# A change to a kernel

A Trainium2 kernel in raw Bass. Each change is traced through the code before it is run; then its result is given, and at the end why.

## The inputs

From the reference program:

~~~python
kernel_name = 'mk_adj_preln_d1_adj_r2_5dbf74'
_drawn_inputs = setup_inputs
def setup_inputs(seed: int=0):
    np.random.seed(seed)
    _w = jnp.asarray
    def _rec_inputs():
        import jax
        import jax.numpy as jnp
        _gk = jax.random.key(seed)
        x = 7.22e-05 + 1 * jax.random.normal(jax.random.fold_in(_gk, 1), (32, 256, 256), jnp.float32)
        _a = jax.random.bernoulli(jax.random.fold_in(_gk, 2), 0.0625, (256, 256))
        _a = jnp.logical_or(_a, jnp.swapaxes(_a, -1, -2))
        _a = jnp.logical_or(_a, jnp.eye(256, dtype=bool))
        _af = _a.astype(jnp.float32)
        _af = _af * jax.random.uniform(jax.random.fold_in(_gk, 3), (256, 256), jnp.float32, 0.05, 0.00390622)
        adj = _af
        return (x, adj)
    x, adj = _rec_inputs()
    def _L0_gnn_setup():
        import jax, jax.numpy as jnp
        import numpy as np
        B, N, D, T = (64, 128, 256, 3)
        def _lin(v, W, b):
            return jnp.einsum('...i,oi->...o', v, W) + b
        key = jax.random.key(seed)
        ks = jax.random.split(key, 12)
        s2 = 1.0 / np.sqrt(2 * D)
        s1 = 1.0 / np.sqrt(D)
        return {'x': jax.random.normal(ks[0], (B, N, D), jnp.float32), 'in_mat': jax.random.uniform(ks[1], (N, N), jnp.float32) / N, 'out_mat': jax.random.uniform(ks[2], (N, N), jnp.float32) / N, 'w3_w': jax.random.normal(ks[3], (D, 2 * D), jnp.float32) * s2, 'w3_b': jnp.zeros((D,), jnp.float32), 'u3_w': jax.random.normal(ks[4], (D, D), jnp.float32) * s1, 'u3_b': jnp.zeros((D,), jnp.float32), 'w4_w': jax.random.normal(ks[5], (D, 2 * D), jnp.float32) * s2, 'w4_b': jnp.zeros((D,), jnp.float32), 'w5_w': jax.random.normal(ks[6], (D, 2 * D), jnp.float32) * s2, 'w5_b': jnp.zeros((D,), jnp.float32), 'u5_w': jax.random.normal(ks[7], (D, D), jnp.float32) * s1, 'u5_b': jnp.zeros((D,), jnp.float32)}
    _L0_gnn_all = _L0_gnn_setup()
    _L0_gnn_in = {k: v for k, v in _L0_gnn_all.items() if k in ('w3_w', 'w3_b', 'u3_w', 'u3_b', 'w4_w', 'w4_b', 'w5_w', 'w5_b', 'u5_w', 'u5_b')}
    del _L0_gnn_all
    return {'x': x, 'adj': adj, 'L0_gnn_w3_w': _L0_gnn_in['w3_w'], 'L0_gnn_w3_b': _L0_gnn_in['w3_b'], 'L0_gnn_u3_w': _L0_gnn_in['u3_w'], 'L0_gnn_u3_b': _L0_gnn_in['u3_b'], 'L0_gnn_w4_w': _L0_gnn_in['w4_w'], 'L0_gnn_w4_b': _L0_gnn_in['w4_b'], 'L0_gnn_w5_w': _L0_gnn_in['w5_w'], 'L0_gnn_w5_b': _L0_gnn_in['w5_b'], 'L0_gnn_u5_w': _L0_gnn_in['u5_w'], 'L0_gnn_u5_b': _L0_gnn_in['u5_b']}
def setup_inputs(seed=0):
    import zlib
    import numpy as np
    out = dict(_drawn_inputs(seed))
    spreads = {'L0_gnn_w3_b': (0.0, 0.417),
     'L0_gnn_u3_b': (0.0, 0.345),
     'L0_gnn_w4_b': (0.0, 0.8),
     'L0_gnn_w5_b': (0.0, 0.1),
     'L0_gnn_u5_b': (0.0, 0.1)}
    factors = {}
    for name, (base, spread) in spreads.items():
        noise = np.random.default_rng([zlib.crc32(name.encode()), seed]).standard_normal(out[name].shape)
        drawn = base * np.exp(spread * noise) if base else spread * noise
        out[name] = jnp.asarray(drawn.astype(out[name].dtype))
    for name, factor in factors.items():
        out[name] = (out[name] * factor).astype(out[name].dtype)
    return out
~~~

## The kernel

This version passes the check below. Parts that the changes do not touch are left out, as marked.

~~~python
from contextlib import ExitStack
import concourse.bass as bass
from concourse import mybir
F32 = mybir.dt.float32
F32R = mybir.dt.float32r
ALU = mybir.AluOpType
ACT = mybir.ActivationFunctionType
P = 128
EPS = 1e-5
STEPS = 3
STREAMS = 2
QD = 4
QP = 32
def gated_graph_network(nc, x, adj, w3_w, w3_b, u3_w, u3_b, w4_w, w4_b, w5_w, w5_b, u5_w, u5_b, out):
    B, N, D = x.shape
    KC = D // P
    NC = N // P
    GB = 2
    COLS = GB * N
    RC = GB * NC
    GROUPS = B // GB
    ROUNDS = GROUPS // STREAMS
    TPR = STEPS * STREAMS
    RUN = RC * KC * QP
    TURN = 16
    SPILL = 16 * QD
    assert KC == 2 and NC == 2 and COLS == 512 and GROUPS % STREAMS == 0 and STREAMS == 2 and RUN == 256
    x_groups = x.rearrange("(g b) (c p) d -> g p b c d", b=GB, p=P)
# ... lines 29 to 31 left out
    with ExitStack() as ctx:
        def sb(name, shape, dt=F32):
            return ctx.enter_context(nc.sbuf_tensor(name, shape, dt))
        def sem(name):
            return ctx.enter_context(nc.semaphore(name))
        def per_stream(name, shape, dt=F32):
            return [sb(f"{name}{s}", shape, dt) for s in range(STREAMS)]
        MATS = ("adj", "u3", "w4", "w3", "w5", "u5")
# ... lines 40 to 45 stand in the diff
        identity = sb("identity", [P, P])
        bias_cols = sb("bias_cols", [P, 5, KC])
        gate_bias = sb("gate_bias", [P, 4, KC])
        table_warm = sb("table_warm", [P, 1])
# ... lines 50 to 55 stand in the diff
        mean_var = per_stream("mean_var", [P, RC, 2])
        var_eps = per_stream("var_eps", [P, RC])
        inv_std = per_stream("inv_std", [P, RC])
        mean_scaled = per_stream("mean_scaled", [P, RC])
        shift = per_stream("shift", [P, RC])
        h0_rows = per_stream("h0_rows", [P, RC, D])
# ... lines 62 to 65 left out
        nat_hi = per_stream("nat_hi", [P, RC, D], F32R)
        nat_lo = per_stream("nat_lo", [P, RC, D], F32R)
        h_t = per_stream("h_t", [P, KC, COLS])
        state_hi = per_stream("state_hi", [P, KC, COLS], F32R)
        state_lo = per_stream("state_lo", [P, KC, COLS], F32R)
        shared = sb("shared", [P, KC, COLS])
        z_gate = sb("z_gate", [P, KC, COLS])
        not_z = sb("not_z", [P, KC, COLS])
        kept_h = sb("kept_h", [P, KC, COLS])
        agg_hi = sb("agg_hi", [P, KC, COLS], F32R)
        agg_lo = sb("agg_lo", [P, KC, COLS], F32R)
        r_gate = sb("r_gate", [P, KC, COLS])
        rh_hi = sb("rh_hi", [P, KC, COLS], F32R)
        rh_lo = sb("rh_lo", [P, KC, COLS], F32R)
        cand = sb("cand", [P, KC, COLS])
        def bank_pair(name):
            return [ctx.enter_context(nc.psum_tensor(f"{name}{c}", [P, 512], F32)) for c in range(2)]
        agg_ps = bank_pair("agg_ps")
        z_ps = bank_pair("z_ps")
        r_ps = bank_pair("r_ps")
        cand_ps = bank_pair("cand_ps")
# ... lines 87 to 92 stand in the diff
        blank_set = sem("blank_set")
        identity_set = sem("identity_set")
        folded_sum = sem("folded_sum")
        mat_turned = sem("mat_turned")
# ... lines 97 to 102 stand in the diff
        ln_scale_done = sem("ln_scale_done")
        h0_done = sem("h0_done")
        h0_turned = sem("h0_turned")
        h0_t_saved = sem("h0_t_saved")
        h0_blocks_done = sem("h0_blocks_done")
        h0_landed = sem("h0_landed")
        out_done = sem("out_done")
        shared_mm = sem("shared_mm")
        agg_mm = sem("agg_mm")
        z_mm = sem("z_mm")
        r_mm = sem("r_mm")
        cand_mm = sem("cand_mm")
        turned_mm = sem("turned_mm")
        shared_saved = sem("shared_saved")
        agg_hi_done = sem("agg_hi_done")
        agg_lo_done = sem("agg_lo_done")
        z_done = sem("z_done")
        r_pre_done = sem("r_pre_done")
        r_done = sem("r_done")
        rh_done = sem("rh_done")
        rh_hi_done = sem("rh_hi_done")
        rh_lo_done = sem("rh_lo_done")
        cand_done = sem("cand_done")
        kept_done = sem("kept_done")
        z_cand_done = sem("z_cand_done")
# ... lines 128 to 132 left out
        state_hi_done = sem("state_hi_done")
        state_lo_done = sem("state_lo_done")
        nat_hi_done = sem("nat_hi_done")
        nat_lo_done = sem("nat_lo_done")
        def count(q, c):
            return 2 * q + (c + 1)
# ... lines 139 to 145 stand in the diff
                    slot(TPR * i + j, j, i, False, True)
            for j in range(STREAMS, TPR):
                slot(TPR * (ROUNDS - 1) + j, j, ROUNDS - 1, False, False)
        LAST = TPR * ROUNDS - 1
# ... lines 150 to 156 stand in the diff
            return h0_t[s][:].rearrange("p m (r k i) -> p k r m i", r=RC, k=KC)[:, c]
        def landed_rows(b):
            return h_rows[:].rearrange("p a (r f) -> p r a f", r=RC)[:, NC * b:NC * (b + 1)]
        def in_order(ap):
            return ap.rearrange("p r (a f) -> p r a f", a=QD)
        block = ctx.enter_context(nc.Block())
        @block.sync
        def _(sp):
            def load_x(g, s):
                sp.dma_start(x_in[s][:].rearrange("p (b c) d -> p b c d", b=GB),
                             x_groups[g]).then_inc(x_loaded[s], 16)
            def load_mat(m):
# ... lines 169 to 182 stand in the diff
                    sp.dma_start(h_scratch[:, :, a].rearrange("m i e -> i m e"),
                                 h_blocks[QP * a:QP * (a + 1)]).then_inc(h_spilled, 16)
                sp.wait_ge(h_spilled, SPILL * (p + 1))
                sp.dma_start(h_rows[:].rearrange("p a e -> p (a e)"),
                             h_scratch.rearrange("m i a e -> (m i) (a e)")).then_inc(h_landed, 16)
            def turn_first(u, s):
                sp.wait_ge(h0_blocks_done, KC * u)
                for m in range(QD):
                    sp.dma_start(h0_scratch[:, :, m].rearrange("a i e -> i a e"),
                                 h0_blocks[QP * m:QP * (m + 1)]).then_inc(h0_spilled, 16)
                sp.wait_ge(h0_spilled, SPILL * u)
                sp.dma_start(h0_t[s][:].rearrange("p m e -> p (m e)"),
# ... lines 195 to 200 stand in the diff
                sp.dma_start(x_out[s][:].rearrange("p (b c) d -> p b c d", b=GB),
                             x_groups[u]).then_inc(residual_loaded[s], 16)
            def store(u, s):
                sp.wait_ge(out_done, 2 * u + 2)
                sp.dma_start(out_groups[u], x_out[s][:].rearrange("p (b c) d -> p b c d", b=GB)
                             ).then_inc(stored[s], 16)
            def slot(q, j, i, first, more):
                back, back_t = place(j - 1)
                last_step = back_t == STEPS - 1
                if j == 2 and more:
                    for s in range(STREAMS):
# ... lines 212 to 225 stand in the diff
                sp.dma_start(out_groups[GROUPS - 1][:, b], x_out[1][:, NC * b:NC * (b + 1)]
                             ).then_inc(stored[1], 16)
            sp.wait_ge(stored[0], 16 * ROUNDS + 16)
            sp.wait_ge(stored[1], 16 * ROUNDS + 32)
        @block.gpsimd
        def _(pool):
            nc.gpsimd.memset(identity[:], 0.0).then_inc(consts_set, 1)
            nc.gpsimd.memset(eps_tile[:], EPS).then_inc(consts_set, 1)
            nc.gpsimd.memset(minus_half[:], -0.5).then_inc(consts_set, 1)
            nc.gpsimd.memset(minus_one[:], -1.0).then_inc(consts_set, 1)
# ... lines 236 to 265 stand in the diff
                ins.then_inc(h0_done, 1)
            def first_rows_hi(u, s):
                act.wait_ge(h0_done, u + 1)
                for b in range(GB):
                    part = slice(NC * b, NC * (b + 1))
                    nc.scalar.activation(nat_hi[s][:, part], h0_rows[s][:, part], ACT.Copy).then_inc(nat_hi_done, 1)
            def first_state_hi(s):
                for c in range(KC):
                    nc.scalar.activation(by_quadrant(state_hi[s][:, c]), first_state(s, c),
                                         ACT.Copy).then_inc(state_hi_done, 1)
            def update_cand(p):
                for c in range(KC):
# ... lines 278 to 318 stand in the diff
                    act.wait_ge(h_landed, TURN * q)
# ... lines 320 to 348 stand in the diff
        def _(dve):
            nc.vector.memset(table_warm[:], 0.0).then_inc(blank_set, 1)
            def layernorm_stats(s, loads):
                dve.wait_ge(x_loaded[s], 16 * loads)
                for rc in range(RC):
                    ins = nc.vector.bn_stats(stats[s][:, rc], x_in[s][:, rc])
                ins.then_inc(stats_done, 1)
            def layernorm_mean_var(s):
                for rc in range(RC):
                    ins = nc.vector.bn_aggr(mean_var[s][:, rc], stats[s][:, rc])
                ins.then_inc(mean_var_done, 1)
            def first_blocks(u, s):
                dve.wait_ge(h0_done, u + 1)
                for k in range(KC):
                    nc.vector.transpose(h0_blocks[:].rearrange("p a (r k i) -> p k r a i", r=RC, k=KC)[:, k],
                                        h0_rows[s][:].rearrange("p r (a j k) -> p k r a j", a=QD, k=KC)[:, k]
                                        ).then_inc(h0_blocks_done, 1)
            def first_rows_lo(q, s):
                for b in range(GB):
                    dve.wait_ge(nat_hi_done, count(q, b))
                    part = slice(NC * b, NC * (b + 1))
                    nc.vector.tensor_tensor(nat_lo[s][:, part], h0_rows[s][:, part],
                                            nat_hi[s][:, part].bitcast(F32), ALU.subtract).then_inc(nat_lo_done, 1)
            def first_state_lo(q, s):
                for c in range(KC):
                    dve.wait_ge(state_hi_done, count(q, c))
                    nc.vector.tensor_tensor(by_quadrant(state_lo[s][:, c]), first_state(s, c),
                                            by_quadrant(state_hi[s][:, c].bitcast(F32)),
                                            ALU.subtract).then_inc(state_lo_done, 1)
            def update(p, s):
                for c in range(KC):
                    dve.wait_ge(cand_done, count(p, c))
                    nc.vector.tensor_tensor(cand[:, c], z_gate[:, c], cand[:, c], ALU.mult).then_inc(z_cand_done, 1)
                    dve.wait_ge(kept_done, count(p, c))
                    dve.wait_ge(z_cand_done, count(p, c))
                    nc.vector.tensor_tensor(h_t[s][:, c], kept_h[:, c], cand[:, c], ALU.add).then_inc(h_done, 1)
            def blocks_of_h(p, s):
                for c in range(KC):
# ... lines 387 to 429 stand in the diff
                    first_rows_lo(q + 1, back)
                if not last_step:
                    for b in range(GB):
                        dve.wait_ge(nat_hi_done, count(q + 1, b))
# ... lines 434 to 443 stand in the diff
                    for b in range(GB):
                        mine = in_order(x_out[back][:, NC * b:NC * (b + 1)])
# ... lines 446 to 486 stand in the diff
            for b in range(GB):
                dve.wait_ge(turned_mm, b + 1)
                mine = x_out[1][:, NC * b:NC * (b + 1)].rearrange("p c (f k) -> p c k f", k=KC)
                nc.vector.tensor_tensor(mine, agg_ps[b][:].rearrange("p (c k f) -> p c k f", c=NC, k=KC), mine,
                                        ALU.add).then_inc(out_done, 1)
        @block.tensor
        def _(pe):
# ... lines 494 to 507 left out
            def waits(signal, q, o):
                return lambda k: pe.wait_ge(signal, count(q, k)) if o == 0 else None
            def wait_whole(signal, q, o):
                return lambda k: pe.wait_ge(signal, whole(q)) if o == 0 and k == 0 else None
            def aggregate(q, s):
                for d in range(KC):
                    cols_d = slice(P * d, P * (d + 1))
                    for b in range(GB):
# ... lines 516 to 522 left out
                        for c in range(NC):
                            rc = NC * b + c
                            mm = pe.matmul(dst, nat_lo[s][:, rc, cols_d], hi["adj"][:, c], start=False,
                                           stop=c == NC - 1)
                    mm.then_inc(agg_mm, 1)
            def close_cand(p):
# ... lines 529 to 567 stand in the diff
                    pe.wait_ge(folded_sum, folded.index(m) + 1)
                else:
                    pe.wait_ge(mat_loaded[m], 16)
                for k in range(2):
                    for o in range(2):
                        if m in on_state:
                            part = rows[m][:, o, 0:D].rearrange("p (f c) -> p c f", c=KC)[:, k]
                        else:
                            part = rows[m][:, o, P * k:P * (k + 1)]
# ... lines 577 to 595 stand in the diff
                pe.wait_ge(h_done, count(LAST, k))
                for b in range(GB):
                    for c in range(NC):
                        at = D * c + P * k
                        mm = pe.transpose(agg_ps[b][:, at:at + P],
                                          h_t[STREAMS - 1][:, k, N * b + P * c:N * b + P * (c + 1)], identity[:])
                    if k == KC - 1:
                        mm.then_inc(turned_mm, 1)
# ... lines 604 to 620 left out
~~~

## The check

Each version is built for the chip and then run in the instruction-level simulator with its race detector on. The run must end, and the outputs must be finite and agree with the reference within bounds. A version can fail by a data race, a semaphore race, a deadlock, NaN or inf, wrong values, a read of memory that it has not written, or a refusal by the build. The simulator fills memory that was never written with NaN and refuses most reads of bytes that still belong to an earlier tile.

## Change 1, to the kernel above

~~~diff
--- before.py
+++ after.py
@@ -40,6 +40,7 @@
         sources = {"adj": adj, "u3": u3_w, "w3": w3_w, "w4": w4_w, "w5": w5_w, "u5": u5_w}
         folded = ("w4", "w3", "w5")
         on_state = ("u3", "u5")
+        WARM_TURNS = 12
         rows = {m: sb(f"rows_{m}", [P, 2, sources[m].shape[1]]) for m in MATS}
         hi = {m: sb(f"{m}_hi", [P, 2, 256], F32R) for m in MATS}
         lo = {m: sb(f"{m}_lo", [P, 2, 256], F32R) for m in MATS}
@@ -50,6 +51,7 @@
         eps_tile = sb("eps_tile", [P, RC])
         minus_half = sb("minus_half", [P, RC])
         minus_one = sb("minus_one", [P, RC])
+        centred = sb("centred", [P, RC, D])
         x_in = per_stream("x_in", [P, RC, D])
         x_out = per_stream("x_out", [P, RC, D])
         stats = per_stream("stats", [P, RC, 6])
@@ -87,6 +89,7 @@
         mat_loaded = {m: sem(f"{m}_loaded") for m in MATS}
         bias_loaded = sem("bias_loaded")
         x_loaded = [sem(f"x_loaded{s}") for s in range(STREAMS)]
+        first_x_loaded = [sem(f"first_x_loaded{b}") for b in range(GB)]
         residual_loaded = [sem(f"residual_loaded{s}") for s in range(STREAMS)]
         stored = [sem(f"stored{s}") for s in range(STREAMS)]
         consts_set = sem("consts_set")
@@ -97,6 +100,13 @@
         mat_hi_set = sem("mat_hi_set")
         mat_lo_set = sem("mat_lo_set")
         bias_set = sem("bias_set")
+        first_stats_done = sem("first_stats_done")
+        first_mean_var_done = sem("first_mean_var_done")
+        first_var_eps_done = sem("first_var_eps_done")
+        first_inv_std_done = sem("first_inv_std_done")
+        first_scale_done = sem("first_scale_done")
+        first_nat_hi_done = sem("first_nat_hi_done")
+        centred_done = sem("centred_done")
         stats_done = sem("stats_done")
         mean_var_done = sem("mean_var_done")
         ln_chain = sem("ln_chain")
@@ -139,7 +149,6 @@
         def whole(q):
             return q + 1
         def run_slots(slot, engine):
-            slot(0, 0, -1, True, True)
             slot(1, 1, 0, False, True)
             with nc.Fori(0, ROUNDS - 1, engines=(engine.engine,), hint_back_edge=True) as i:
                 for j in range(STREAMS, TPR + STREAMS):
@@ -150,7 +159,7 @@
         def place(j):
             return j % STREAMS, (j // STREAMS) % STEPS
         def prep_bank(n):
-            return (*z_ps, *r_ps, *cand_ps)[n]
+            return (*z_ps, *r_ps, *agg_ps)[n]
         def by_quadrant(ap):
             return ap.rearrange("p (r m i) -> p r m i", r=RC, m=QD)
         def first_state(s, c):
@@ -169,14 +178,13 @@
                 sp.dma_start(rows[m][:], sources[m].rearrange("(p c) k -> p c k", c=2)).then_inc(mat_loaded[m], 16)
             for s in range(STREAMS):
                 sp.sem_inc(stored[s], 16)
-            load_x(0, 0)
-            load_mat("u3")
+            for b in range(GB):
+                sp.dma_start(x_in[0][:, NC * b:NC * (b + 1)], x_groups[0][:, b]).then_inc(first_x_loaded[b], 16)
+            load_mat("w4")
+            load_x(1, 1)
             load_mat("w3")
             for n, b in enumerate((w3_b, u3_b, w4_b, w5_b, u5_b)):
                 sp.dma_start(bias_cols[:, n], b.rearrange("(p c) -> p c", c=KC)).then_inc(bias_loaded, 16)
-            load_x(1, 1)
-            load_mat("w5")
-            load_mat("u5")
             def turn_rows(p):
                 sp.wait_ge(h_blocks_done, count(p, KC - 1))
                 for a in range(QD):
@@ -195,6 +203,7 @@
                              h0_scratch.rearrange("a i m e -> (a i) (m e)")).then_inc(h0_landed, 16)
             def refill(u, s):
                 sp.wait_ge(h0_done, u - 1)
+                sp.wait_ge(nat_hi_done, GB)
                 load_x(u, s)
             def load_residual(u, s, i):
                 sp.wait_ge(stored[s], 16 * i + 16)
@@ -212,14 +221,12 @@
                         refill(STREAMS * i + (STREAMS + s), s)
                 if j in (3, 4):
                     load_residual(STREAMS * i + (j - 3), j - 3, i)
-                if not first:
-                    turn_rows(q - 1)
+                turn_rows(q - 1)
                 if j in (4, 5) and more:
                     turn_first(STREAMS * i + (STREAMS + j - 4), j - 4)
-                if first:
-                    turn_first(1, 1)
-                if last_step and not first:
+                if last_step:
                     store(STREAMS * i + back, back)
+            turn_first(1, 1)
             run_slots(slot, sp)
             for b in range(GB):
                 sp.wait_ge(out_done, 2 * (GROUPS - 1) + b + 1)
@@ -236,30 +243,52 @@
             pool.wait_ge(consts_set, 4)
             nc.gpsimd.affine_select(out=identity[:], in_=identity[:], compare_op=ALU.not_equal, fill=1.0,
                                     base=0, pattern=[[-1, P]], channel_multiplier=1).then_inc(identity_set, 1)
-            def ln_scale(u, s):
-                pool.wait_ge(mean_var_done, u + 1)
+            def fold(m):
+                pool.wait_ge(mat_loaded[m], 16)
+                nc.gpsimd.tensor_tensor(rows[m][:, :, 0:D], rows[m][:, :, 0:D], rows[m][:, :, D:2 * D],
+                                        ALU.add).then_inc(folded_sum, 1)
+            def sum_biases():
+                pool.wait_ge(bias_loaded, 80)
+                for gate, (a, b) in enumerate(((0, 1), (2, 1), (3, 4))):
+                    nc.gpsimd.tensor_tensor(gate_bias[:, gate], bias_cols[:, a], bias_cols[:, b],
+                                            ALU.add).then_inc(bias_set, 1)
+                pool.wait_ge(bias_set, 3)
+                nc.gpsimd.tensor_tensor(gate_bias[:, 3], gate_bias[:, 0], minus_one[:, 0:KC],
+                                        ALU.mult).then_inc(bias_set, 1)
+            def ln_scale(n, s):
+                pool.wait_ge(mean_var_done, n + 1)
                 nc.gpsimd.tensor_tensor(var_eps[s][:], mean_var[s][:, :, 1], eps_tile[:], ALU.add).then_inc(ln_chain, 1)
-                pool.wait_ge(ln_chain, 3 * u + 1)
+                pool.wait_ge(ln_chain, 3 * n + 1)
                 nc.gpsimd.tensor_tensor(inv_std[s][:], var_eps[s][:], minus_half[:], ALU.pow).then_inc(ln_chain, 1)
-                pool.wait_ge(ln_chain, 3 * u + 2)
+                pool.wait_ge(ln_chain, 3 * n + 2)
                 nc.gpsimd.tensor_tensor(mean_scaled[s][:], mean_var[s][:, :, 0], inv_std[s][:],
                                         ALU.mult).then_inc(ln_chain, 1)
-                pool.wait_ge(ln_chain, 3 * u + 3)
+                pool.wait_ge(ln_chain, 3 * n + 3)
                 nc.gpsimd.tensor_tensor(shift[s][:], mean_scaled[s][:], minus_one[:],
                                         ALU.mult).then_inc(ln_scale_done, 1)
-            for s in range(STREAMS):
-                ln_scale(s, s)
-            with pool.Fori(1, ROUNDS) as i:
+            def first_inv_std(n, s, part):
+                pool.wait_ge(first_var_eps_done, n)
+                span = slice(part[0], part[-1] + 1)
+                nc.gpsimd.tensor_tensor(inv_std[s][:, span], var_eps[s][:, span], minus_half[:, span],
+                                        ALU.pow).then_inc(first_inv_std_done, 1)
+            for b in range(GB):
+                first_inv_std(b + 1, 0, range(NC * b, NC * (b + 1)))
+            for m in folded:
+                fold(m)
+            first_inv_std(GB + 1, 1, range(RC))
+            sum_biases()
+            with pool.Fori(0, ROUNDS - 1) as i:
                 for s in range(STREAMS):
                     ln_scale(STREAMS * i + s, s)
         @block.scalar
         def _(act):
             act.dma_start(rows["adj"][:], adj.rearrange("(c p) k -> p c k", p=P)).then_inc(mat_loaded["adj"], 16)
-            act.dma_start(rows["w4"][:], w4_w.rearrange("(p c) k -> p c k", c=2)).then_inc(mat_loaded["w4"], 16)
+            act.dma_start(rows["u3"][:], u3_w.rearrange("(p c) k -> p c k", c=2)).then_inc(mat_loaded["u3"], 16)
             act.wait_ge(blank_set, 1)
             nc.scalar.activation(table_warm[:], table_warm[:], ACT.Sigmoid)
-            def normalise(u, s):
-                act.wait_ge(ln_scale_done, u + 1)
+            act.dma_start(rows["w5"][:], w5_w.rearrange("(p c) k -> p c k", c=2)).then_inc(mat_loaded["w5"], 16)
+            act.dma_start(rows["u5"][:], u5_w.rearrange("(p c) k -> p c k", c=2)).then_inc(mat_loaded["u5"], 16)
+            def normalise(s):
                 for rc in range(RC):
                     ins = nc.scalar.activation(h0_rows[s][:, rc], x_in[s][:, rc], ACT.Relu,
                                                bias=shift[s][:, rc:rc + 1], scale=inv_std[s][:, rc:rc + 1])
@@ -278,41 +307,43 @@
                     act.wait_ge(cand_mm, count(p, c))
                     nc.scalar.activation(cand[:, c], cand_ps[c][:], ACT.Tanh,
                                          bias=gate_bias[:, 2, c:c + 1]).then_inc(cand_done, 1)
+            def save_agg_hi(q):
+                for c in range(KC):
+                    act.wait_ge(agg_mm, count(q, c))
+                    nc.scalar.activation(agg_hi[:, c], agg_ps[c][:], ACT.Copy).then_inc(agg_hi_done, 1)
+            def save_shared(q):
+                for c in range(KC):
+                    act.wait_ge(shared_mm, count(q, c))
+                    nc.scalar.activation(shared[:, c], z_ps[c][:], ACT.Copy).then_inc(shared_saved, 1)
+            def reset(q):
+                for c in range(KC):
+                    act.wait_ge(r_pre_done, count(q, c))
+                    nc.scalar.activation(r_gate[:, c], r_gate[:, c], ACT.Sigmoid,
+                                         bias=gate_bias[:, 1, c:c + 1]).then_inc(r_done, 1)
+                for c in range(KC):
+                    act.wait_ge(rh_done, count(q, c))
+                    nc.scalar.activation(rh_hi[:, c], r_gate[:, c], ACT.Copy).then_inc(rh_hi_done, 1)
+            def z_sigmoids(q, c):
+                act.wait_ge(z_mm, count(q, c))
+                nc.scalar.activation(z_gate[:, c], z_ps[c][:], ACT.Sigmoid, bias=gate_bias[:, 0, c:c + 1])
+                nc.scalar.activation(not_z[:, c], z_ps[c][:], ACT.Sigmoid, scale=-1.0,
+                                     bias=gate_bias[:, 3, c:c + 1]).then_inc(z_done, 1)
             def slot(q, j, i, first, more):
                 s, t = place(j)
                 back, back_t = place(j - 1)
                 last_step = back_t == STEPS - 1
                 u_next = STREAMS * i + (STREAMS + back)
-                if not first:
-                    update_cand(q - 1)
-                for c in range(KC):
-                    act.wait_ge(agg_mm, count(q, c))
-                    nc.scalar.activation(agg_hi[:, c], agg_ps[c][:], ACT.Copy).then_inc(agg_hi_done, 1)
-                if first:
-                    normalise(1, 1)
+                update_cand(q - 1)
+                save_agg_hi(q)
                 if not last_step:
                     for c in range(KC):
                         act.wait_ge(h_done, count(q - 1, c))
                         nc.scalar.activation(state_hi[back][:, c], h_t[back][:, c], ACT.Copy).then_inc(state_hi_done, 1)
-                for c in range(KC):
-                    act.wait_ge(shared_mm, count(q, c))
-                    nc.scalar.activation(shared[:, c], z_ps[c][:], ACT.Copy).then_inc(shared_saved, 1)
-                for c in range(KC):
-                    act.wait_ge(r_pre_done, count(q, c))
-                    nc.scalar.activation(r_gate[:, c], r_gate[:, c], ACT.Sigmoid,
-                                         bias=gate_bias[:, 1, c:c + 1]).then_inc(r_done, 1)
-                for c in range(KC):
-                    act.wait_ge(rh_done, count(q, c))
-                    nc.scalar.activation(rh_hi[:, c], r_gate[:, c], ACT.Copy).then_inc(rh_hi_done, 1)
-                def z_sigmoids(c):
-                    act.wait_ge(z_mm, count(q, c))
-                    nc.scalar.activation(z_gate[:, c], z_ps[c][:], ACT.Sigmoid, bias=gate_bias[:, 0, c:c + 1])
-                    nc.scalar.activation(not_z[:, c], z_ps[c][:], ACT.Sigmoid, scale=-1.0,
-                                         bias=gate_bias[:, 3, c:c + 1]).then_inc(z_done, 1)
-                if not first:
-                    act.wait_ge(kept_done, count(q - 1, KC - 1))
-                    act.wait_ge(z_cand_done, count(q - 1, KC - 1))
-                z_sigmoids(0)
+                save_shared(q)
+                reset(q)
+                act.wait_ge(kept_done, count(q - 1, KC - 1))
+                act.wait_ge(z_cand_done, count(q - 1, KC - 1))
+                z_sigmoids(q, 0)
                 if last_step and more:
                     first_rows_hi(u_next, back)
                 if not last_step:
@@ -320,29 +351,49 @@
                     for b in range(GB):
                         nc.scalar.activation(in_order(nat_hi[back][:, NC * b:NC * (b + 1)]), landed_rows(b),
                                              ACT.Copy).then_inc(nat_hi_done, 1)
-                z_sigmoids(1)
+                z_sigmoids(q, 1)
                 if last_step and more:
                     act.wait_ge(h0_landed, TURN * u_next)
                     first_state_hi(back)
                 if more and j in (STEPS, STEPS + 1):
-                    normalise(STREAMS * i + (STREAMS + j - STEPS), j - STEPS)
+                    act.wait_ge(ln_scale_done, STREAMS * i + (1 + j - STEPS))
+                    normalise(j - STEPS)
             def mat_hi(n):
                 act.wait_ge(mat_turned, n + 1)
                 nc.scalar.activation(hi[MATS[n]][:].rearrange("p k o -> p (k o)"), prep_bank(n)[:],
                                      ACT.Copy).then_inc(mat_hi_set, 1)
+            def first_nat_hi(b):
+                act.wait_ge(first_scale_done, b + 1)
+                for c in range(NC):
+                    rc = NC * b + c
+                    nc.scalar.activation(nat_hi[0][:, rc], x_in[0][:, rc], ACT.Relu, bias=shift[0][:, rc:rc + 1],
+                                         scale=inv_std[0][:, rc:rc + 1]
+                                         ).then_inc(nat_hi_done if c == NC - 1 else first_nat_hi_done, 1)
             mat_hi(0)
+            first_nat_hi(0)
             mat_hi(1)
-            normalise(0, 0)
-            first_rows_hi(0, 0)
+            first_nat_hi(1)
             mat_hi(2)
             for c in range(KC):
                 act.wait_ge(h0_turned, c + 1)
-                nc.scalar.activation(first_state(0, c), by_quadrant(agg_ps[c][:]), ACT.Copy).then_inc(h0_t_saved, 1)
-            act.wait_ge(h0_t_saved, 2)
-            first_state_hi(0)
-            for n in range(3, len(MATS)):
-                mat_hi(n)
+                nc.scalar.activation(state_hi[0][:, c], cand_ps[c][:], ACT.Relu).then_inc(state_hi_done, 1)
+            save_agg_hi(0)
+            mat_hi(3)
+            save_shared(0)
+            mat_hi(4)
+            for c in range(KC):
+                act.wait_ge(state_lo_done, c + 1)
+                nc.scalar.activation(first_state(0, c), by_quadrant(cand_ps[c][:]), ACT.Relu).then_inc(h0_t_saved, 1)
+            mat_hi(5)
+            act.wait_ge(first_scale_done, GB + 1)
+            normalise(1)
             act.wait_ge(bias_set, 4)
+            reset(0)
+            z_sigmoids(0, 0)
+            first_rows_hi(1, 1)
+            z_sigmoids(0, 1)
+            act.wait_ge(h0_landed, TURN)
+            first_state_hi(1)
             run_slots(slot, act)
             update_cand(LAST)
         @block.vector
@@ -387,43 +438,53 @@
                     dve.wait_ge(h_done, count(p, c))
                     nc.vector.transpose(h_blocks[:].rearrange("p m (r j k) -> p k r m j", r=RC, k=KC)[:, c],
                                         by_quadrant(h_t[s][:, c])).then_inc(h_blocks_done, 1)
+            def save_agg_lo(q):
+                for c in range(KC):
+                    dve.wait_ge(agg_hi_done, count(q, c))
+                    nc.vector.tensor_tensor(agg_lo[:, c], agg_ps[c][:], agg_hi[:, c].bitcast(F32),
+                                            ALU.subtract).then_inc(agg_lo_done, 1)
+            def r_sums(q):
+                for c in range(KC):
+                    dve.wait_ge(r_mm, count(q, c))
+                    dve.wait_ge(shared_saved, count(q, c))
+                    nc.vector.tensor_tensor(r_gate[:, c], r_ps[c][:], shared[:, c], ALU.add).then_inc(r_pre_done, 1)
+            def reset_state(q, old):
+                for c in range(KC):
+                    dve.wait_ge(r_done, count(q, c))
+                    nc.vector.tensor_tensor(by_quadrant(r_gate[:, c]), by_quadrant(r_gate[:, c]), old(c),
+                                            ALU.mult).then_inc(rh_done, 1)
+            def save_rh_lo(q):
+                dve.wait_ge(rh_hi_done, count(q, KC - 1))
+                nc.vector.tensor_tensor(rh_lo[:], r_gate[:], rh_hi[:].bitcast(F32), ALU.subtract).then_inc(rh_lo_done, 1)
+            def keep_state(q, old):
+                for c in range(KC):
+                    dve.wait_ge(z_done, count(q, c))
+                    nc.vector.tensor_tensor(by_quadrant(kept_h[:, c]), by_quadrant(not_z[:, c]), old(c),
+                                            ALU.mult).then_inc(kept_done, 1)
             def slot(q, j, i, first, more):
                 s, t = place(j)
                 back, back_t = place(j - 1)
                 last_step = back_t == STEPS - 1
-                if not first:
-                    update(q - 1, back)
-                    blocks_of_h(q - 1, back)
-                for c in range(KC):
-                    dve.wait_ge(agg_hi_done, count(q, c))
-                    nc.vector.tensor_tensor(agg_lo[:, c], agg_ps[c][:], agg_hi[:, c].bitcast(F32),
-                                            ALU.subtract).then_inc(agg_lo_done, 1)
+                update(q - 1, back)
+                blocks_of_h(q - 1, back)
+                save_agg_lo(q)
                 if not last_step:
                     for c in range(KC):
                         dve.wait_ge(state_hi_done, count(q + 1, c))
                         nc.vector.tensor_tensor(state_lo[back][:, c], h_t[back][:, c],
                                                 state_hi[back][:, c].bitcast(F32),
                                                 ALU.subtract).then_inc(state_lo_done, 1)
-                if first:
-                    first_blocks(1, 1)
                 if j in (4, 5) and more:
                     dve.wait_ge(h0_landed, TURN * (STREAMS * i + (STREAMS + j - 5)))
                     first_blocks(STREAMS * i + (STREAMS + j - 4), j - 4)
                 def old(c):
                     return first_state(s, c) if t == 0 else by_quadrant(h_t[s][:, c])
-                for c in range(KC):
-                    dve.wait_ge(r_mm, count(q, c))
-                    dve.wait_ge(shared_saved, count(q, c))
-                    nc.vector.tensor_tensor(r_gate[:, c], r_ps[c][:], shared[:, c], ALU.add).then_inc(r_pre_done, 1)
-                for c in range(KC):
-                    dve.wait_ge(r_done, count(q, c))
-                    nc.vector.tensor_tensor(by_quadrant(r_gate[:, c]), by_quadrant(r_gate[:, c]), old(c),
-                                            ALU.mult).then_inc(rh_done, 1)
+                r_sums(q)
+                reset_state(q, old)
                 if j in (2, 3) and more:
-                    layernorm_stats(j - 2, i + 2)
-                    dve.wait_ge(stats_done, STREAMS * i + j + 1)
-                dve.wait_ge(rh_hi_done, count(q, KC - 1))
-                nc.vector.tensor_tensor(rh_lo[:], r_gate[:], rh_hi[:].bitcast(F32), ALU.subtract).then_inc(rh_lo_done, 1)
+                    layernorm_stats(j - 2, i + (2 if j == 3 else 1))
+                    dve.wait_ge(stats_done, STREAMS * i + (j - 1))
+                save_rh_lo(q)
                 if j in (2, 3) and more:
                     layernorm_mean_var(j - 2)
                 if last_step and more:
@@ -434,10 +495,7 @@
                         nc.vector.tensor_tensor(in_order(nat_lo[back][:, NC * b:NC * (b + 1)]), landed_rows(b),
                                                 in_order(nat_hi[back][:, NC * b:NC * (b + 1)].bitcast(F32)),
                                                 ALU.subtract).then_inc(nat_lo_done, 1)
-                for c in range(KC):
-                    dve.wait_ge(z_done, count(q, c))
-                    nc.vector.tensor_tensor(by_quadrant(kept_h[:, c]), by_quadrant(not_z[:, c]), old(c),
-                                            ALU.mult).then_inc(kept_done, 1)
+                keep_state(q, old)
                 if last_step and not first:
                     dve.wait_ge(residual_loaded[back], 16 * i + 16)
                     dve.wait_ge(h_landed, TURN * q)
@@ -446,41 +504,77 @@
                         nc.vector.tensor_tensor(mine, landed_rows(b), mine, ALU.add).then_inc(out_done, 1)
                 if last_step and more:
                     first_state_lo(q + 1, back)
-            def fold(m):
-                dve.wait_ge(mat_loaded[m], 16)
-                nc.vector.tensor_tensor(rows[m][:, :, 0:D], rows[m][:, :, 0:D], rows[m][:, :, D:2 * D],
-                                        ALU.add).then_inc(folded_sum, 1)
             def mat_lo(n):
                 m = MATS[n]
                 dve.wait_ge(mat_hi_set, n + 1)
                 nc.vector.tensor_tensor(lo[m][:].rearrange("p k o -> p (k o)"), prep_bank(n)[:],
                                         hi[m][:].rearrange("p k o -> p (k o)").bitcast(F32),
                                         ALU.subtract).then_inc(mat_lo_set, 1)
-            def sum_biases():
-                dve.wait_ge(bias_loaded, 80)
-                for gate, (a, b) in enumerate(((0, 1), (2, 1), (3, 4))):
-                    nc.vector.tensor_tensor(gate_bias[:, gate], bias_cols[:, a], bias_cols[:, b],
-                                            ALU.add).then_inc(bias_set, 1)
-                dve.wait_ge(bias_set, 3)
-                nc.vector.tensor_scalar(gate_bias[:, 3], gate_bias[:, 0], -1.0, None, ALU.mult).then_inc(bias_set, 1)
-            layernorm_stats(0, 1)
-            dve.wait_ge(stats_done, 1)
-            layernorm_mean_var(0)
-            fold("w4")
+            def first_mean_var(n, s, part):
+                for rc in part:
+                    ins = nc.vector.bn_stats(stats[s][:, rc], x_in[s][:, rc])
+                ins.then_inc(first_stats_done, 1)
+                dve.wait_ge(first_stats_done, n)
+                for rc in part:
+                    ins = nc.vector.bn_aggr(mean_var[s][:, rc], stats[s][:, rc])
+                ins.then_inc(first_mean_var_done, 1)
+                dve.wait_ge(first_mean_var_done, n)
+                span = slice(part[0], part[-1] + 1)
+                nc.vector.tensor_scalar(var_eps[s][:, span], mean_var[s][:, span, 1], EPS, None,
+                                        ALU.add).then_inc(first_var_eps_done, 1)
+            def first_shift(n, s, part):
+                dve.wait_ge(first_inv_std_done, n)
+                span = slice(part[0], part[-1] + 1)
+                nc.vector.scalar_tensor_tensor(shift[s][:, span], mean_var[s][:, span, 0], -1.0, inv_std[s][:, span],
+                                               ALU.mult, ALU.mult).then_inc(first_scale_done, 1)
+            def centre(b):
+                for c in range(NC):
+                    rc = NC * b + c
+                    ins = nc.vector.tensor_scalar(centred[:, rc], x_in[0][:, rc], inv_std[0][:, rc:rc + 1],
+                                                  shift[0][:, rc:rc + 1], ALU.mult, ALU.add)
+                ins.then_inc(centred_done if b == 0 else h0_done, 1)
+            def first_nat_lo(b):
+                dve.wait_ge(centred_done if b == 0 else h0_done, 1)
+                dve.wait_ge(nat_hi_done, b + 1)
+                part = slice(NC * b, NC * (b + 1))
+                nc.vector.scalar_tensor_tensor(nat_lo[0][:, part], centred[:, part], 0.0,
+                                               nat_hi[0][:, part].bitcast(F32), ALU.max,
+                                               ALU.subtract).then_inc(nat_lo_done, 1)
+            halves = [range(NC * b, NC * (b + 1)) for b in range(GB)]
+            for b in range(GB):
+                dve.wait_ge(first_x_loaded[b], 16)
+                first_mean_var(b + 1, 0, halves[b])
+            first_shift(1, 0, halves[0])
             mat_lo(0)
+            dve.wait_ge(first_scale_done, 1)
+            centre(0)
+            first_shift(2, 0, halves[1])
+            first_nat_lo(0)
+            dve.wait_ge(first_scale_done, 2)
+            centre(1)
             mat_lo(1)
-            fold("w3")
-            first_rows_lo(0, 0)
+            first_nat_lo(1)
             mat_lo(2)
-            fold("w5")
-            first_state_lo(0, 0)
+            for c in range(KC):
+                dve.wait_ge(state_hi_done, c + 1)
+                nc.vector.scalar_tensor_tensor(state_lo[0][:, c], cand_ps[c][:], 0.0, state_hi[0][:, c].bitcast(F32),
+                                               ALU.max, ALU.subtract).then_inc(state_lo_done, 1)
+            save_agg_lo(0)
             mat_lo(3)
-            sum_biases()
+            dve.wait_ge(x_loaded[1], 16)
+            first_mean_var(3, 1, range(RC))
             mat_lo(4)
+            first_shift(3, 1, range(RC))
+            r_sums(0)
             mat_lo(5)
-            layernorm_stats(1, 1)
-            dve.wait_ge(stats_done, 2)
-            layernorm_mean_var(1)
+            first_blocks(1, 1)
+            for c in range(KC):
+                dve.wait_ge(h0_t_saved, c + 1)
+            reset_state(0, lambda c: first_state(0, c))
+            save_rh_lo(0)
+            first_rows_lo(1, 1)
+            keep_state(0, lambda c: first_state(0, c))
+            first_state_lo(1, 1)
             run_slots(slot, dve)
             update(LAST, STREAMS - 1)
             dve.wait_ge(residual_loaded[1], 16 * ROUNDS)
@@ -529,39 +623,35 @@
                 for o in range(KC):
                     product(cand_ps[o], "u5", o, rh_hi, rh_lo, waits(rh_hi_done, p, o), wait_whole(rh_lo_done, p, o),
                             False, cand_mm)
+            def state_product(q, s):
+                for o in range(KC):
+                    product(z_ps[o], "u3", o, state_hi[s], state_lo[s], waits(state_hi_done, q, o),
+                            waits(state_lo_done, q, o), True, shared_mm)
+            def reset_product(q, o):
+                product(r_ps[o], "w4", o, agg_hi, agg_lo, waits(agg_hi_done, q, o), waits(agg_lo_done, q, o),
+                        True, r_mm)
+            def update_product(q, o):
+                pe.wait_ge(shared_saved, count(q, o))
+                product(z_ps[o], "w3", o, agg_hi, agg_lo, waits(agg_hi_done, q, o), waits(agg_lo_done, q, o),
+                        False, z_mm)
+            def open_cand(q, o):
+                product(cand_ps[o], "w5", o, agg_hi, agg_lo, waits(agg_hi_done, q, o),
+                        waits(agg_lo_done, q, o), True, None)
             def slot(q, j, i, first, more):
                 s, t = place(j)
-                if first:
-                    pe.wait_ge(mat_lo_set, 1)
-                    pe.wait_ge(h0_t_saved, 2)
-                else:
-                    close_cand(q - 1)
+                close_cand(q - 1)
                 aggregate(q, s)
-                if first:
-                    pe.wait_ge(mat_lo_set, 2)
                 for o in range(KC):
-                    if not first:
-                        pe.wait_ge(z_done, count(q - 1, o))
-                    product(z_ps[o], "u3", o, state_hi[s], state_lo[s], waits(state_hi_done, q, o),
-                            waits(state_lo_done, q, o), True, shared_mm)
-                if first:
-                    pe.wait_ge(mat_lo_set, 4)
+                    pe.wait_ge(z_done, count(q - 1, o))
+                state_product(q, s)
                 for o in range(KC):
-                    if not first:
-                        pe.wait_ge(r_pre_done, count(q - 1, o))
-                    product(r_ps[o], "w4", o, agg_hi, agg_lo, waits(agg_hi_done, q, o), waits(agg_lo_done, q, o),
-                            True, r_mm)
+                    pe.wait_ge(r_pre_done, count(q - 1, o))
+                    reset_product(q, o)
                 for o in range(KC):
-                    pe.wait_ge(shared_saved, count(q, o))
-                    product(z_ps[o], "w3", o, agg_hi, agg_lo, waits(agg_hi_done, q, o), waits(agg_lo_done, q, o),
-                            False, z_mm)
-                if first:
-                    pe.wait_ge(mat_lo_set, 6)
+                    update_product(q, o)
                 for o in range(KC):
-                    if not first:
-                        pe.wait_ge(cand_done, count(q - 1, o))
-                    product(cand_ps[o], "w5", o, agg_hi, agg_lo, waits(agg_hi_done, q, o),
-                            waits(agg_lo_done, q, o), True, None)
+                    pe.wait_ge(cand_done, count(q - 1, o))
+                    open_cand(q, o)
             def turn_mat(n):
                 m = MATS[n]
                 if m in folded:
@@ -577,19 +667,68 @@
                         at = 256 * k + P * o
                         mm = pe.transpose(prep_bank(n)[:, at:at + P], part, identity[:])
                 mm.then_inc(mat_turned, 1)
+            def first_aggregate_hi(b):
+                cols_b = slice(N * b, N * (b + 1))
+                for c in range(NC):
+                    rc = NC * b + c
+                    if c == 0:
+                        pe.wait_ge(first_nat_hi_done, b + 1)
+                    else:
+                        pe.wait_ge(nat_hi_done, b + 1)
+                    for d in range(KC):
+                        pe.matmul(agg_ps[d][:, cols_b], nat_hi[0][:, rc, P * d:P * (d + 1)], hi["adj"][:, c],
+                                  start=rc == 0, stop=False, skip_group_check=True)
+                    if rc == 0:
+                        pe.wait_ge(mat_lo_set, 1)
+                    for d in range(KC):
+                        pe.matmul(agg_ps[d][:, cols_b], nat_hi[0][:, rc, P * d:P * (d + 1)], lo["adj"][:, c],
+                                  start=False, stop=False, skip_group_check=True)
+            def first_aggregate_lo(b):
+                pe.wait_ge(nat_lo_done, b + 1)
+                for d in range(KC):
+                    for c in range(NC):
+                        mm = pe.matmul(agg_ps[d][:, N * b:N * (b + 1)], nat_lo[0][:, NC * b + c, P * d:P * (d + 1)],
+                                       hi["adj"][:, c], start=False, stop=c == NC - 1, skip_group_check=True)
+                    if b == GB - 1:
+                        mm.then_inc(agg_mm, 1)
+            def turn_first_rows(b):
+                pe.wait_ge(centred_done if b == 0 else h0_done, 1)
+                for k in range(KC):
+                    for rc in range(NC * b, NC * (b + 1)):
+                        part = centred[:, rc].rearrange("p (f c) -> p c f", c=KC)[:, k]
+                        mm = pe.transpose(cand_ps[k][:, P * rc:P * (rc + 1)], part, identity[:])
+                    if b == GB - 1:
+                        mm.then_inc(h0_turned, 1)
             pe.wait_ge(identity_set, 1)
+            for n in range(WARM_TURNS):
+                pe.transpose(agg_ps[1][:, 0:P], identity[:], identity[:])
             turn_mat(0)
             turn_mat(1)
+            pe.wait_ge(mat_hi_set, 1)
+            first_aggregate_hi(0)
             turn_mat(2)
-            pe.wait_ge(h0_done, 1)
-            for k in range(KC):
-                for rc in range(RC):
-                    part = h0_rows[0][:, rc].rearrange("p (f c) -> p c f", c=KC)[:, k]
-                    mm = pe.transpose(agg_ps[k][:, P * rc:P * (rc + 1)], part, identity[:])
-                mm.then_inc(h0_turned, 1)
+            turn_first_rows(0)
+            first_aggregate_hi(1)
+            first_aggregate_lo(0)
+            turn_first_rows(1)
+            first_aggregate_lo(1)
             turn_mat(3)
+            pe.wait_ge(mat_lo_set, 2)
+            state_product(0, 0)
+            pe.wait_ge(agg_lo_done, 1)
             turn_mat(4)
+            pe.wait_ge(mat_lo_set, 3)
+            reset_product(0, 0)
+            pe.wait_ge(mat_lo_set, 4)
+            reset_product(0, 1)
             turn_mat(5)
+            for o in range(KC):
+                update_product(0, o)
+            pe.wait_ge(mat_lo_set, 5)
+            pe.wait_ge(h0_t_saved, KC)
+            for o in range(KC):
+                open_cand(0, o)
+            pe.wait_ge(mat_lo_set, 6)
             run_slots(slot, pe)
             close_cand(LAST)
             for k in range(KC):
~~~

### Trace

1. Hunks in order.
- `WARM_TURNS`, the buffer `centred` [128, 4, 256] fp32, two `first_x_loaded` and seven `first_*`/`centred_done` semaphores are added.
- `run_slots` loses slot 0. `prep_bank` maps n = 4, 5 to `agg_ps` instead of `cand_ps`.
- SP loads x group 0 in two halves, then w4, x group 1, w3 and the biases. `refill` gains a wait, and `turn_first(1, 1)` moves before the slots.
- Pool takes over `fold`, `sum_biases` and the first `pow`. Its `ln_scale` counts from 0 in the loop.
- ACT loads u3, w5 and u5, and slot 0 is written out by hand.
- DVE gets a hand-written prologue with `first_mean_var`, `first_shift`, `centre` and `first_nat_lo`.
- PE gets warm transposes, a split first aggregate, and transposes of `centred` into `cand_ps`.

2. Space: `centred` adds 4 KiB per partition. The printed buffers come to roughly 150 KiB plus a few left-out ones, far below the 208 KiB the Trainium skill's SBUF page gives as usable.

3. First statistics. DVE waits `first_x_loaded[b]` at 16 for its own half; each half has its own semaphore. `first_mean_var` raises `first_stats_done`, `first_mean_var_done` and `first_var_eps_done` to n = 1, 2, then 3 for stream 1, with a wait between each dependent pair. Pool waits n before `pow`, and `first_shift(n)` waits `first_inv_std_done` n. Pool runs 1, 2, the folds, then 3, which matches. `minus_half` is covered by `consts_set` 4. The operands are SBUF fp32 and legal on Pool.

4. Are `inv_std` and `shift` ready when ACT reads them in `first_nat_hi(b)`? `act.wait_ge(first_scale_done, b + 1)` follows DVE's write of shift, which itself followed the wait on Pool's `inv_std`. `centre(b)` is preceded by its own `dve.wait_ge(first_scale_done, ...)`, so the same-engine read-after-write that the skill's VectorE page warns of is guarded. Closed.

5. `h0_done` now has two incrementing engines. `centre(1)` gives 1; `normalise(1)` on ACT gives 2. Can ACT's increment meet the wait for 1? `normalise(1)` stands behind `act.wait_ge(first_scale_done, GB + 1)`; `first_shift(3, ...)` is issued on DVE after `first_nat_lo(1)` has waited `h0_done` 1. So the order is forced. `first_blocks(1, 1)` waits 2. SP reaches `refill(2, 0)` only after `turn_first(1, 1)`, and x_in[0]'s ACT readers are covered by `nat_hi_done` at GB.

6. Counters after slot 0: `nat_hi_done` rises once per b (only c = 1), so 2; c = 0 raises `first_nat_hi_done`. `nat_lo_done`, `state_hi_done`, `state_lo_done`, `agg_mm` and `agg_hi_done` each reach 2. `first_rows_hi(1, 1)` brings `nat_hi_done` to 4, and `first_rows_lo(1, 1)` waits `count(1, b)` = 3, 4. These agree with the loop.

7. Layernorm counters in the loop. At i = 0, j = 2: `x_loaded[0]` is waited at 16, and the first increment on it is `refill(2, 0)`. At j = 3, `x_loaded[1]` is waited at 32: the initial load plus `refill(3, 1)`. `stats_done` waits are 1 and 2; `mean_var_done` n + 1 = 1, 2; `ln_chain` 3n + 1 onward; ACT waits `ln_scale_done` 1 at j = 3 and 2 at j = 4. For general i `stats_done`, `mean_var_done` and `ln_scale_done` each advance by 2. Pool makes ROUNDS - 1 trips, as does the slot loop.

8. First aggregate in PSUM. The warm turns set bits in `agg_ps[1]` columns 0:128. For rc = 0, `start=rc==0` clears the whole bank's bits per the skill's PSUM page and overwrites columns 0:256. For b = 1, start is False, but columns 256:512 have clear bits, so rc = 2's hi product overwrites and later ones add. Does another start fall in that bank in between? `turn_mat(2)` writes r_ps[0] and `turn_first_rows` writes `cand_ps`; neither touches it. `agg_mm` is raised per d at the last product of b = 1, when both halves are done.

9. Operands there: rc 0 waits `first_nat_hi_done` 1 and `mat_hi_set` 1; lo["adj"] waits `mat_lo_set` 1; rc 1 waits `nat_hi_done` 1. For b = 1 the counts are 2. The lo part waits `nat_lo_done` b + 1. All written before read.

10. Values: `centred` is x * inv_std + shift; the transposed Relu goes to `state_hi`, and the max(., 0) remainder to `state_lo`. `nat_hi` + `nat_lo` rebuilds max(centred, 0), as `first_nat_lo` subtracts the actual `nat_hi`. `cand_ps[k]` holds column P*rc + token for feature 2f + k, the same layout that `first_state(0, c)` previously took from `agg_ps`. Feature chunks match.

11. `cand_ps` use. PE raises `h0_turned` per k after rc 2, 3; rc 0, 1 came earlier on the same queue. ACT reads bank c, DVE reads it after `state_hi_done` c + 1, and ACT reads it again after `state_lo_done` c + 1. These waits keep ACT and DVE from being in the same bank at once, so no collision. PE reopens with `open_cand` after `pe.wait_ge(h0_t_saved, KC)`.

12. Bank reuse for preparation. z banks: `mat_lo_set` 2 precedes `state_product`. `turn_mat(4)` into agg_ps[0] stands after `agg_lo_done` 1. `turn_mat(5)` into agg_ps[1] has no wait of its own: is agg_ps[1] still read? `reset_product(0, 0)` uses `waits(agg_lo_done, q, o)`, which at o = 0 waits counts 1 and 2, so DVE has finished, and ACT before it. r_ps[0] is reused after `mat_lo_set` 3, r_ps[1] after 4. Slot 1's aggregate into `agg_ps` follows `mat_lo_set` 6.

13. Deadlock walk.
- ACT: mat_hi(2) needs turn_mat(2), behind first_aggregate_hi(0), which needs mat_lo(0) and nat_hi 1, both earlier.
- DVE mat_lo(2) sits before state_lo; ACT mat_hi(2) sits before state_hi. Consistent.
- ACT mat_hi(3) needs turn_mat(3), behind first_aggregate_lo(1), satisfied by first_nat_lo(1). save_shared follows state_product. mat_hi(4) follows agg_lo_done 1.
- DVE first_mean_var(3) needs x_loaded[1], and mat_lo(4) needs mat_hi(4). r_sums(0) needs r_mm, behind mat_lo_set 4, already given. mat_hi(5) needs turn_mat(5), behind reset_product(0, 1).
- ACT then waits first_scale_done 3, given before r_sums. reset(0) meets DVE's reset_state after first_blocks(1, 1), which needs normalise(1), already issued.
- `h0_landed` at TURN needs SP's turn_first, fed by first_blocks. No cycle appears.

14. Matrices: the fold order w4, w3, w5 matches `folded.index(m) + 1` at turns 2, 3, 4. u3, w5 and u5 each have exactly one load, on ACT, in the same layout as `load_mat`. `bias_set` reaches 4 on Pool with a wait at 3 before the product reads `gate_bias[:, 0]`; ACT waits 4 before `reset(0)`.

15. Loop waits on PE: `z_done` for both o is now waited before `state_product`. ACT issues `z_sigmoids(q - 1, 1)` ahead of `update_cand(q - 1)`, so no new cycle.

16. Forecast: no fault was met. The riskiest new access is `turn_mat(5)` into agg_ps[1], closed by `waits(agg_lo_done, q, o)` in `reset_product(0, 0)`. The next is the b = 1 accumulation without start, closed by `start=rc==0` on the same bank. A remainder of doubt lies in the left-out `product` and matmul check lines. A pass is expected.

Verdict before the run: it passes the check (chance of passing: 87 in 100).

### Result

The version passed the check. It also gave the right result on a Trainium2 chip.

## Why change 1 passed

A near version deadlocked:

~~~text
DeadlockException: Deadlock detected!
simulate(): machine quiescent with 55 timeline(s) still parked — deadlock:
  core 0 I-1783: parked on SemWait { wait: SyncWait { sync_type: semaphore, id: 153, ant_name: Some("rh_hi_done"), wait_mode: sem_ge_imm, wait_value: Some(1), wait_reg: None }, receive_overhead_ns: 29 }
  core 0 I-1803: parked on Devic
~~~

From that version to this one:

~~~diff
--- before.py
+++ after.py
@@ -533,7 +533,7 @@
                     ins = nc.vector.tensor_scalar(centred[:, rc], x_in[0][:, rc], inv_std[0][:, rc:rc + 1],
                                                   shift[0][:, rc:rc + 1], ALU.mult, ALU.add)
-                ins.then_inc(centred_done, 1)
+                ins.then_inc(centred_done if b == 0 else h0_done, 1)
             def first_nat_lo(b):
-                dve.wait_ge(centred_done, b + 1)
+                dve.wait_ge(centred_done if b == 0 else h0_done, 1)
                 dve.wait_ge(nat_hi_done, b + 1)
                 part = slice(NC * b, NC * (b + 1))
@@ -693,5 +693,5 @@
                         mm.then_inc(agg_mm, 1)
             def turn_first_rows(b):
-                pe.wait_ge(centred_done, b + 1)
+                pe.wait_ge(centred_done if b == 0 else h0_done, 1)
                 for k in range(KC):
                     for rc in range(NC * b, NC * (b + 1)):
~~~

`h0_done` could most easily have broken. The old ACT prologue's `normalise(0, 0)` is gone, yet later waits keep absolute counts: `first_blocks(1, 1)` and `first_rows_hi(1, 1)` both run `wait_ge(h0_done, u + 1)`, so 2. The line that keeps the total right is `ins.then_inc(centred_done if b == 0 else h0_done, 1)`: `centre(1)` gives 1 and `normalise(1)` gives 2. The rule comes from the code: a `wait_ge` on a semaphore that is raised by 1 each time needs as many increments as it names.

The near version sent both `centre` increments to `centred_done`, so before these waits `h0_done` got only 1, from `normalise(1)`. DVE then stays at `first_blocks(1, 1)` and never reaches `reset_state(0, ...)`. `rh_done` does not rise, ACT stays in `reset(0)`, and `rh_hi_done` stays 0. The message shows a wait for `rh_hi_done` at 1. That is likely PE's `close_cand(0)`, since `count(0, 0)` is 1, while DVE's `save_rh_lo(0)` asks for 2. The message names neither the engine nor `h0_done`; the link is read from the code.

The waits in `first_nat_lo` and `turn_first_rows` had to follow, because `centred_done` now reaches only 1. The old kernel had `normalise(0, 0)` as its first increment.

The trace in hindsight. The forecast was right. Step 5 decided it: `centre(1)` "gives 1; `normalise(1)` on ACT gives 2", with ACT's increment forced behind `first_shift(3, ...)`, and `first_blocks(1, 1)` waiting 2. Step 13 carries that into the deadlock walk. Step 1 says that Pool takes over the first `pow`, but `ln_scale` already ran it on Pool, and what moved to DVE is the work around it. Step 12's closing of agg_ps[1] rests on the left-out body of `product`, which must call its wait for both k; step 16 admits that doubt. The simulator pass settles it for the simulator, and the chip run gave the right result. Step 16 ranks `turn_mat(5)` as riskiest, whereas the near version broke on the `h0_done` count.

To carry over. When a first iteration is peeled out of a loop and a helper is dropped, recount each semaphore that helper raised against the absolute values its remaining waits use, and add the missing increment at the replacement write, or renumber the waits, as this change does for `ln_scale_done`.
